# A change to a kernel

A Trainium2 kernel in raw Bass. Each change is traced through the code before it is run; then its result is given, and at the end why.

## The inputs

From the reference program:

~~~python
kernel_name = 'mk_adj_resnorm_d4_adj_512_f62af0'
~~~

The reference program's inputs, by name, type and shape:

~~~text
x: float32 [128, 64, 512]
adj: float32 [128, 64, 64]
L0_gnn_Wv: float32 [512, 512]
L0_gnn_bv: float32 [512]
L0_gnn_aw: float32 [1024, 1]
L0_gnn_ab: float32 [1]
L0_gnn_Wk: float32 [3, 512, 512]
L0_gnn_bk: float32 [3, 512]
L1_gnn_W1: float32 [512, 512]
L1_gnn_b1: float32 [512]
L1_gnn_W2: float32 [512, 512]
L1_gnn_b2: float32 [512]
L1_gnn_W3: float32 [512, 512]
L1_gnn_b3: float32 [512]
L2_gnn_Wq_w: float32 [512, 512]
L2_gnn_Wq_b: float32 [512]
L2_gnn_Wk_w: float32 [512, 512]
L2_gnn_Wk_b: float32 [512]
L2_gnn_Wv_w: float32 [512, 512]
L2_gnn_Wv_b: float32 [512]
L3_gnn_W_qk: float32 [128, 512]
L3_gnn_W_v: float32 [512, 512]
~~~

## The kernel

This version passes the check below. Parts that the changes do not touch are left out, as marked.

~~~python
from contextlib import ExitStack
import concourse.bass as bass
from concourse import mybir
F32 = mybir.dt.float32
F32R = mybir.dt.float32r
ALU = mybir.AluOpType
ACT = mybir.ActivationFunctionType
AX = mybir.AxisListType
H, L = 0, 1
PASSES = ((H, H), (H, L), (L, H))
P = 128
LAYERS = 4
LN_EPS = 1e-5
ROWSUM_EPS = 1e-12
SLOPE = 0.2
def wait(eng, sem, count):
    if isinstance(count, int) and count <= 0:
        return
    eng.wait_ge(sem, count)
def build(nc, x, adj, Wv0, bv0, aw0, ab0, Wk0, bk0, W1, b1, W2, b2, W3, b3,
          Wq2, bq2, Wk2, bk2, Wv2, bv2, Wqk3, Wv3, out):
    graphs, N, D = x.shape
    C = D // P
    PAIRS = graphs * N // P
    E3 = Wqk3.shape[0] // 2
    SCALE3 = float(E3) ** -0.5
    HALVES = (slice(0, N), slice(N, P))
    assert 2 * N == P and D == 512 and 2 * E3 == P and PAIRS > 2 * LAYERS - 2
    x_pairs = x.rearrange("(t g) n d -> t (g n) d", g=2)
    out_pairs = out.rearrange("(t g) n d -> t (g n) d", g=2)
    adj_pairs = adj.rearrange("(t g) i j -> t (g i) j", g=2)
    adj_graphs = adj.rearrange("(t g) i j -> t g i j", g=2)
    with ExitStack() as ctx:
        def sb(name, shape, dt=F32):
            return ctx.enter_context(nc.sbuf_tensor(name, shape, dt))
        def sem(name):
            return ctx.enter_context(nc.semaphore(name))
        EDGE = ROW = 2
# ... lines 39 to 47 left out
        with ExitStack() as early:
            aw_all, bv_all, *bias_hops = (early.enter_context(nc.sbuf_tensor(n, [P, w, D], F32)) for n, w in
                                          (("aw_all", 2), ("bv_all", 1), ("bias_hop1", 1), ("bias_hop2", 1)))
        w_v3 = sb("w_v3", [P, 2, C, D + 2 * E3], F32R)
        ident = sb("ident", [P, P])
        same_graph = sb("same_graph", [P, P])
        node_ident = sb("node_ident", [P, N])
        bias_hop, bias_gcn1, bias_gcn2, bias_gcn3, bias_key2, bias_v2 = (
            sb(f"bias_{n}", [P, D]) for n in ("hop", "gcn1", "gcn2", "gcn3", "key2", "v2"))
        cols = sb("cols", [P, 96])
        used_cols = [0]
        def col(n=1):
            used_cols[0] += n
            return cols[:, used_cols[0] - n:used_cols[0]]
        edge_const = col()
        row_const = col()
        minus_half = col()
        pad = col()
        x0_in = sb("x0_in", [P, D])
        adj0 = sb("adj0", [P, N])
        SLOTS = 5
        with ExitStack() as staging:
            def stage(name, shape, dt=F32):
                return staging.enter_context(nc.sbuf_tensor(name, shape, dt))
            raw = [stage(f"raw{i}", [P, C, D]) for i in range(SLOTS)]
            ones = stage("ones", [P, P])
            bq_col = stage("bq_col", [P, C])
            bk_col = stage("bk_col", [P, C])
            bq_wide = stage("bq_wide", [P, C, P])
            edge_raw = stage("edge_raw", [P, C, 2])
            row_raw = stage("row_raw", [P, C, 2])
            ab_all = stage("ab_all", [P, 1])
            sums = stage("sums", [P, 3])
        x0T = sb("x0T", [P, 2, C, P], F32R)
        hop_y = sb("hop_y", [P, 2, D], F32R)
        work3 = sb("work3", [P, 2, N])
        edge0, diag0 = work3[:, 0, :], work3[:, 1, :]
        diag3 = diag0
        trans0 = sb("trans0", [P, P])
        trans0T = sb("trans0T", [P, 2, P], F32R)
        x1 = sb("x1", [P, D])
        x0_res = sb("x0_res", [P, D])
        hidden1 = query2 = x0_res
        node1 = sb("node1", [P, 2, D], F32R)
        feat1 = sb("feat1", [P, 2, C, P], F32R)
        adj_blocks = sb("adj_blocks", [P, 2, P])
        adjT = sb("adjT", [P, 2, 2, P], F32R)
        x2 = sb("x2", [P, D])
        x2T = sb("x2T", [P, 2, C, P], F32R)
        value2 = sb("value2", [P, 2, D], F32R)
        adj2 = sb("adj2", [P, N])
        attn2 = sb("attn2", [P, N])
        probs2 = sb("probs2", [P, P])
        probs2T = sb("probs2T", [P, 2, P], F32R)
        x3 = sb("x3", [P, D])
        x3T = sb("x3T", [P, 2, C, P], F32R)
        query2T = x3T
        q3 = sb("q3", [P, E3])
        k3 = sb("k3", [P, 2, E3], F32R)
        sum_of = [x0_res, x1, x2, x3]
        norm_of = [x0_res, x2, x3, x3]
        edge_i = col()
        rowsum0, inv0 = col(), col()
        rowbias2 = col()
        rowsum2, inv2 = col(), col()
        w3, max3, exp3, sum3, inv3, gate3 = col(), col(), col(), col(), col(), col()
        stats = [col(6) for _ in range(LAYERS)]
        moments = [col(2) for _ in range(LAYERS)]
        var_eps = [col() for _ in range(LAYERS)]
        rstd = [col() for _ in range(LAYERS)]
        shift = {l: col() for l in (0, 3)}
        SETUP_GROUPS = C + 3 + 2 * C + 1
        BANK = 512
        bank = [ctx.enter_context(nc.psum_tensor(f"bank{i}", [P, BANK], F32)) for i in range(4)]
        pair_a = ctx.enter_context(nc.psum_tensor("pair_a", [P, 2 * BANK], F32))
        pair_b = ctx.enter_context(nc.psum_tensor("pair_b", [P, 2 * BANK], F32))
        hop1_ps, mid_ps, turn_ps, gcn_ps = (b[:] for b in bank)
        banks = [b[:] for b in bank] + [pair_a[:, 0:BANK], pair_a[:, BANK:], pair_b[:, 0:BANK], pair_b[:, BANK:]]
        LEAD_A, LEAD_B = D // 2, (D + 2 * E3) // 2
        junk = pair_b[:, BANK:]
        wide_a = pair_a[:, BANK - LEAD_A:BANK - LEAD_A + D + EDGE]
        wide_b = pair_b[:, BANK - LEAD_B:BANK - LEAD_B + D + 2 * E3]
        edge_bc_ps = pair_a[:, BANK:BANK + N]
        adjT_ps = pair_a[:, 0:2 * P]
        queryT_ps = pair_a[:, 0:BANK]
        scores_ps = pair_a[:, BANK:BANK + 2 * P].rearrange("p (a n) -> p a n", a=2)
        mix_ps = pair_b[:, 0:BANK]
        nbr3_ps = pair_b[:, 2 * BANK - 3 * N:2 * BANK - N].rearrange("p (a n) -> p a n", a=2)
        w3_bc_ps = pair_b[:, 2 * BANK - N:2 * BANK]
        s_slot = [sem(f"slot{i}") for i in range(SLOTS)]
        s_vec_loaded = sem("vec_loaded")
        VECTORS = 6
        s_bias_loaded = sem("bias_loaded")
        BIASES = 7
        s_pool_const = sem("pool_const")
        s_pool_lo = sem("pool_lo")
        s_dve_setup = sem("dve_setup")
        PLAIN_SLOT = ((3, 16), (4, 16), (2, 32), (3, 32), (4, 32), (2, 48))
        ON_POOL = 2
        s_plain_hi = sem("plain_hi")
        s_plain_lo = sem("plain_lo")
        s_edge_used = sem("edge_used")
        s_small_ready = sem("small_ready")
        s_group = sem("setup_group")
        s_group_hi = sem("setup_group_hi")
        s_group_out = sem("setup_group_out")
        s_setup_dve = sem("setup_dve_done")
        names = """
            x0_loaded res_loaded adj0_loaded blocks_loaded adj2_loaded out_stored
            x0T_mm x0T_hi x0T_lo hop2_mm diag0 edge_i edge_bc_mm edge_sum edge_lrelu edge_exp
            alpha0 den0 inv0 trans0 trans0T_mm trans0T_hi trans0T_lo y2_hi y2_lo
            hop12_mm y1_hi y1_lo hop0_mm hop_mm hop_bias
            adjT_mm adjT_hi adjT_lo x1_bias x2_bias turn1_mm feat_hi feat_lo support_mm node_hi node_lo gcn_mm hidden1
            x2T_mm x2T_hi x2T_lo query_mm query2 queryT_mm queryT_hi queryT_lo value_mm value_hi value_lo
            scores_mm rowbias2 scores2 exp2 attn2 inv2 probs2 probs2T_mm probs2T_hi probs2T_lo mix_mm
            x3T_mm x3T_hi x3T_lo value3_mm q3 k3_hi k3_lo nbr3_mm w3 diag3 w3_bc_mm
            max3 neg3 exp3_all exp3 inv3 gate3
        """.split()
# ... lines 166 to 171 left out
        s_shift = {l: sem(f"shift{l}") for l in shift}
        s_x = [sem(f"x{l + 1}") for l in range(LAYERS)]
        class Step:
            def __init__(self, t):
                self.t = t
            def on(self, layer):
                return not isinstance(self.t, int) or 0 <= self.t - layer < PAIRS
            def now(self, layer):
                n = self.t - layer + 1
                return max(0, min(n, PAIRS)) if isinstance(n, int) else n
            def before(self, layer):
                n = self.t - layer
                return max(0, min(n, PAIRS)) if isinstance(n, int) else n
            def pair_follows(self):
                return not isinstance(self.t, int) or self.t < PAIRS - 1
            def blocks_follow(self):
                return not isinstance(self.t, int) or self.t < PAIRS + LAYERS - 2
        def run_steps(eng, body):
            for t in range(LAYERS):
                body(Step(t))
            with eng.Fori(LAYERS, PAIRS - 1) as t:
                body(Step(t))
            for t in range(PAIRS - 1, PAIRS + LAYERS - 1):
                body(Step(t))
        block = ctx.enter_context(nc.Block())
        @block.sync
        def _(sp):
            sp.dma_start(bq_col[:], bq2.rearrange("(c p) -> p c", p=P), allow_slow_non_contiguous=True) \
                .then_inc(s_vec_loaded, 16)
            sp.dma_start(bk_col[:], bk2.rearrange("(c p) -> p c", p=P), allow_slow_non_contiguous=True) \
                .then_inc(s_vec_loaded, 16)
            def load(i):
                w, slot, free, count = matrices[i]
                if free is not None:
                    sp.wait_ge(free, count)
                dst = raw[slot][:, 0, :] if w.shape[0] == P else raw[slot][:]
                src = w if w.shape[0] == P else w.rearrange("(c p) n -> p c n", p=P)
                sp.dma_start(dst, src).then_inc(s_slot[slot], 16)
            matrices = [(Wq2, 0, None, 0), (Wk2, 1, None, 0), (Wv0, 2, None, 0), (Wk0[1], 3, None, 0),
                        (Wk0[2], 4, None, 0), (Wk0[0], 2, s_edge_used, 1), (W1, 3, s_plain_lo, 1),
                        (W2, 4, s_plain_lo, 2), (W3, 2, s_plain_lo, 3), (Wv2, 0, s_group, C + 2),
                        (Wv3, 1, s_group, C + 2), (Wqk3, 3, s_plain_lo, 4)]
            load(0)
            load(1)
            def row(v):
                return v.rearrange("(a n) -> a n", a=1)
            for i in range(2):
                sp.dma_start(aw_all[:, i, :], aw0[i * D:(i + 1) * D].rearrange("n b -> b n").broadcast_to([P, D])) \
                    .then_inc(s_vec_loaded, 16)
            sp.dma_start(bv_all[:, 0, :], row(bv0).broadcast_to([P, D])).then_inc(s_vec_loaded, 16)
            sp.dma_start(ab_all[:], row(ab0).broadcast_to([P, 1])).then_inc(s_vec_loaded, 16)
            load(2)
            load(3)
            for dst, b in ((bias_hop[:], bk0[0]), (bias_hops[0][:, 0, :], bk0[1]), (bias_hops[1][:, 0, :], bk0[2]), (bias_gcn1[:], b1),
                           (bias_gcn2[:], b2), (bias_gcn3[:], b3), (bias_v2[:], bv2)):
                sp.dma_start(dst, row(b).broadcast_to([P, D])).then_inc(s_bias_loaded, 16)
            sp.dma_start(x0_in[:], x_pairs[0]).then_inc(s["x0_loaded"], 16)
            sp.dma_start(adj0[:], adj_pairs[0]).then_inc(s["adj0_loaded"], 16)
            for i in range(4, len(matrices)):
                load(i)
            sp.wait_ge(s_setup_dve, 1)
            sp.wait_ge(s_pool_lo, ON_POOL)
            sp.wait_ge(s_group, SETUP_GROUPS)
            sp.wait_ge(s_pool_const, 3)
            def body(st):
                t = st.t
                nxt = Step(t + 1)
                if st.blocks_follow():
                    wait(sp, s["adjT_mm"], t)
                    for slot, layer in ((0, 1), (1, 3)):
                        if nxt.on(layer):
                            for g in range(2):
                                sp.dma_start(adj_blocks[HALVES[g], slot, HALVES[g]],
                                             adj_graphs[t + 1 - layer, g]).then_inc(s["blocks_loaded"], 16)
                if st.pair_follows():
                    wait(sp, s["x0T_mm"], st.now(0))
                    sp.dma_start(x0_in[:], x_pairs[t + 1]).then_inc(s["x0_loaded"], 16)
                    wait(sp, s["alpha0"], st.now(0))
                    sp.dma_start(adj0[:], adj_pairs[t + 1]).then_inc(s["adj0_loaded"], 16)
                if nxt.on(2):
                    wait(sp, s["attn2"], st.now(2))
                    sp.dma_start(adj2[:], adj_pairs[t - 1]).then_inc(s["adj2_loaded"], 16)
                if st.on(0):
                    wait(sp, s["turn1_mm"], 3 * st.now(1))
                    wait(sp, s["x1_bias"], st.now(1))
                    wait(sp, s["queryT_mm"], st.now(2))
                    sp.dma_start(x0_res[:], x_pairs[t]).then_inc(s["res_loaded"], 16)
                if st.on(3):
                    sp.wait_ge(s_x[3], st.now(3))
                    sp.dma_start(out_pairs[t - 3], x3[:]).then_inc(s["out_stored"], 16)
            run_steps(sp, body)
            sp.wait_ge(s["out_stored"], 16 * PAIRS)
        @block.gpsimd
        def _(pool):
            nc.gpsimd.memset(ident[:], 0.0).then_inc(s_pool_const, 1)
            pool.wait_ge(s_pool_const, 1)
            nc.gpsimd.affine_select(out=ident[:], in_=ident[:], compare_op=ALU.not_equal, fill=1.0,
                                    base=0, pattern=[[-1, P]], channel_multiplier=1).then_inc(s_pool_const, 1)
            nc.gpsimd.memset(minus_half, -0.5)
            for i in range(len(plain) - ON_POOL, len(plain)):
                w = plain[i]
                pool.wait_ge(s_plain_hi, i + 1)
                nc.gpsimd.tensor_tensor(w[:, L, :, 0:D], raw[PLAIN_SLOT[i][0]][:], w[:, H, :, 0:D].bitcast(F32),
                                        ALU.subtract).then_inc(s_pool_lo, 1)
            pool.wait_ge(s_setup_dve, 1)
            pool.wait_ge(s_pool_lo, ON_POOL)
            pool.wait_ge(s_group, SETUP_GROUPS)
            nc.gpsimd.memset(trans0[:], 0.0)
            nc.gpsimd.memset(probs2[:], 0.0)
            nc.gpsimd.memset(adj_blocks[:], 0.0).then_inc(s_pool_const, 1)
            pool.wait_ge(s_bias_loaded, 16 * BIASES)
            def inv_std(layer, count):
                pool.wait_ge(s_vareps[layer], count)
                nc.gpsimd.tensor_tensor(rstd[layer], var_eps[layer], minus_half, ALU.pow).then_inc(s_rstd[layer], 1)
            def body(st):
                n0, n1, n2, n3 = (st.now(l) for l in range(LAYERS))
                if st.on(1):
                    pool.wait_ge(s_x[0], n1)
                    wait(pool, s_x[1], st.before(1))
                    nc.gpsimd.tensor_tensor(x1[:], x0_res[:], bias_gcn3[:], ALU.add).then_inc(s["x1_bias"], 1)
                if st.on(2):
                    pool.wait_ge(s["x2T_mm"], n2)
                    nc.gpsimd.tensor_tensor(x2[:], x2[:], bias_v2[:], ALU.add).then_inc(s["x2_bias"], 1)
                for layer, count in ((3, n3), (2, n2), (0, n0), (1, n1)):
                    if st.on(layer):
                        inv_std(layer, count)
            run_steps(pool, body)
        def blocks_wait(eng, st):
            if isinstance(st.t, int):
                loads = 2 * (min(st.t + 1, PAIRS) + max(0, min(st.t - 1, PAIRS)))
            else:
                loads = 2 * (2 * st.t)
            eng.wait_ge(s["blocks_loaded"], 16 * loads)
        @block.tensor
        def _(pe):
            mm = nc.tensor.matmul
            group = [0]
            def begin():
                if group[0] >= 8:
                    pe.wait_ge(s_group_out, group[0] - 7)
                if group[0] == 7:
                    pe.wait_ge(s_edge_used, 1)
                group[0] += 1
                return banks[(group[0] - 1) % 8]
            pe.wait_ge(s_slot[0], 16)
            pe.wait_ge(s_slot[1], 16)
            pe.wait_ge(s_small_ready, 1)
# ... lines 319 to 355 left out
            def turn(dst, src):
                for c in range(C):
                    last = nc.tensor.transpose(dst[:, c * P:(c + 1) * P], src[:, c * P:(c + 1) * P], ident[:])
                return last
            def rows_times(dst, xT, w, chunks=range(C), stop=True):
                for c in chunks:
                    for i, (a, b) in enumerate(PASSES):
                        last = mm(dst, xT[:, a, c, :], w[:, b, c, :], start=c == 0 and i == 0,
                                  stop=stop and c == C - 1 and i == 2)
                return last
            def rows_times_wide(dst, xT, w, lead, stop=True):
                for c in range(C):
                    for i, (a, b) in enumerate(PASSES):
                        for part in (slice(0, lead), slice(lead, dst.shape[1])):
                            last = mm(dst[:, part], xT[:, a, c, :], w[:, b, c, part], start=c == 0 and i == 0,
                                      stop=stop and c == C - 1 and i == 2)
                return last
            def mix(dst, mT, y, start=True, stop=True):
                for i, (a, b) in enumerate(PASSES):
                    last = mm(dst, mT[a], y[:, b], start=start and i == 0, stop=stop and i == 2)
                return last
            def high_low(t):
                return [t[:, H], t[:, L]]
            def support(count, w):
                pe.wait_ge(s["feat_hi"], count)
                pe.wait_ge(s["feat_lo"], count)
                rows_times(gcn_ps, feat1, w).then_inc(s["support_mm"], 1)
            def aggregate(count):
                pe.wait_ge(s["node_hi"], count)
                pe.wait_ge(s["node_lo"], count)
                mix(gcn_ps, [adjT[:, a, 0, :] for a in (H, L)], node1).then_inc(s["gcn_mm"], 1)
            def turn_hidden(count):
                pe.wait_ge(s["hidden1"], count)
                turn(gcn_ps, hidden1).then_inc(s["turn1_mm"], 1)
            def turn_x0(count):
                pe.wait_ge(s["x0_loaded"], 16 * count)
                turn(turn_ps, x0_in).then_inc(s["x0T_mm"], 1)
            def begin_hop1(count):
                pe.wait_ge(s["x0T_hi"], count)
                pe.wait_ge(s["x0T_lo"], count)
                rows_times(hop1_ps, x0T, w_hop1, chunks=range(C - 1), stop=False)
            def body(st):
                zero, one, two, three = (st.on(l) for l in range(LAYERS))
                n0, n1, n2, n3 = (st.now(l) for l in range(LAYERS))
                p0, p1, p2, p3 = (st.before(l) for l in range(LAYERS))
                if zero:
                    rows_times(hop1_ps, x0T, w_hop1, chunks=range(C - 1, C), stop=False)
                if three:
                    pe.wait_ge(s_x[2], n3)
                    wait(pe, s["x0T_lo"], n0)
                    turn(turn_ps, x3).then_inc(s["x3T_mm"], 1)
                if one:
                    pe.wait_ge(s_x[0], n1)
                    wait(pe, s_sum[1], p1)
                    turn(gcn_ps, x0_res).then_inc(s["turn1_mm"], 1)
                if zero:
                    wait(pe, s["adjT_lo"], st.t)
                    wait(pe, s["exp2"], p2)
                    rows_times_wide(wide_a, x0T, w_hop2, LEAD_A).then_inc(s["hop2_mm"], 1)
                if two:
                    pe.wait_ge(s_x[1], n2)
                    wait(pe, s_sum[0], p0)
                    turn(mid_ps, x2).then_inc(s["x2T_mm"], 1)
                if one:
                    support(3 * p1 + 1, w_gcn1)
                if zero:
                    pe.wait_ge(s["diag0"], n0)
                    pe.wait_ge(s["edge_i"], n0)
                    pe.wait_ge(s["y2_lo"], n0)
                    mm(edge_bc_ps, same_graph[:], diag0[:], start=True, stop=True).then_inc(s["edge_bc_mm"], 1)
                if three:
                    pe.wait_ge(s["x3T_hi"], n3)
                    pe.wait_ge(s["x3T_lo"], n3)
                    wait(pe, s_sum[2], p2)
                    rows_times_wide(wide_b, x3T, w_v3, LEAD_B).then_inc(s["value3_mm"], 1)
                if one:
                    aggregate(3 * p1 + 1)
                if two:
                    pe.wait_ge(s["x2T_hi"], n2)
# ... lines 435 to 437 left out
                    rows_times_wide(wide_a, x2T, w_qk2, LEAD_A).then_inc(s["query_mm"], 1)
                if one:
                    turn_hidden(2 * p1 + 1)
                if three:
                    pe.wait_ge(s["q3"], n3)
                    pe.wait_ge(s["k3_hi"], n3)
# ... lines 444 to 450 left out
                if two:
                    rows_times(mid_ps, x2T, w_v2).then_inc(s["value_mm"], 1)
                if three:
                    pe.wait_ge(s["diag3"], n3)
                    mm(w3_bc_ps, same_graph[:], diag3[:], start=True, stop=True).then_inc(s["w3_bc_mm"], 1)
                if one:
                    support(3 * p1 + 2, w_gcn2)
                if two:
                    pe.wait_ge(s["query2"], n2)
# ... lines 460 to 466 left out
                if zero:
# ... lines 468 to 470 left out
                    rows_times(mid_ps, x0T, w_hop0, chunks=range(1), stop=False)
                if one:
                    aggregate(3 * p1 + 2)
                if two:
                    pe.wait_ge(s["queryT_hi"], n2)
# ... lines 476 to 480 left out
                if zero:
                    rows_times(mid_ps, x0T, w_hop0, chunks=range(1, 2), stop=False)
                if one:
                    turn_hidden(2 * p1 + 2)
                if zero:
                    rows_times(mid_ps, x0T, w_hop0, chunks=range(2, C), stop=False).then_inc(s["hop0_mm"], 1)
# ... lines 487 to 495 left out
                if st.blocks_follow():
# ... lines 497 to 502 left out
                    last.then_inc(s["adjT_mm"], 1)
                if st.pair_follows():
                    wait(pe, s["probs2T_lo"], n2)
                    wait(pe, s["trans0T_lo"], n0)
                    wait(pe, s["x3T_lo"], n3)
                    turn_x0(st.t + 2)
                if two:
# ... lines 510 to 514 left out
                    mix(mix_ps, high_low(probs2T), value2).then_inc(s["mix_mm"], 1)
                if one:
                    support(3 * p1 + 3, w_gcn3)
                if st.pair_follows():
                    begin_hop1(st.t + 2)
                if one:
                    aggregate(3 * p1 + 3)
            turn_x0(1)
            begin_hop1(1)
            run_steps(pe, body)
        @block.scalar
        def _(act):
            def copy(dst, src):
                return nc.scalar.activation(dst, src, ACT.Copy)
            for i, w in enumerate(plain):
                slot, count = PLAIN_SLOT[i]
                act.wait_ge(s_slot[slot], count)
                copy(w[:, H, :, 0:D], raw[slot][:]).then_inc(s_plain_hi, 1)
            act.wait_ge(s_plain_lo, 1)
            group = 0
            for dst in ([w_qk2[:, H, c, 0:D] for c in range(C)] + [None] * 3
# ... lines 536 to 538 left out
                if dst is None:
                    continue
                act.wait_ge(s_group, group)
                src = banks[(group - 1) % 8]
                if group == SETUP_GROUPS:
                    src = src.rearrange("p (c n) -> p c n", c=C)
                copy(dst, src).then_inc(s_group_hi, 1)
            act.wait_ge(s_setup_dve, 1)
            act.wait_ge(s_pool_lo, ON_POOL)
            def chunks(ps):
                return ps.rearrange("p (c n) -> p c n", c=C)
            def high(dst, src, ready, ready_count, done):
                act.wait_ge(ready, ready_count)
                copy(dst, src).then_inc(done, 1)
            def turn_x0(count):
                act.wait_ge(s["x0T_mm"], count)
                wait(act, s["hop0_mm"], count - 1)
                copy(x0T[:, H], chunks(turn_ps)).then_inc(s["x0T_hi"], 1)
            def feat_high(count, function=ACT.Relu):
                wait(act, s["support_mm"], count - 1)
                act.wait_ge(s["turn1_mm"], count)
                nc.scalar.activation(feat1[:, H], chunks(gcn_ps), function).then_inc(s["feat_hi"], 1)
            def normalise(l, count):
                act.wait_ge(s_shift[l], count)
                nc.scalar.activation(norm_of[l][:], sum_of[l][:], ACT.Identity, bias=shift[l], scale=rstd[l]) \
                    .then_inc(s_x[l], 1)
            def node_high(count):
                wait(act, s["gcn_mm"], count - 1)
                high(node1[:, H], gcn_ps, s["support_mm"], count, s["node_hi"])
            def body(st):
                zero, one, two, three = (st.on(l) for l in range(LAYERS))
                n0, n1, n2, n3 = (st.now(l) for l in range(LAYERS))
                p0, p1, p2, p3 = (st.before(l) for l in range(LAYERS))
                if three:
                    wait(act, s["scores_mm"], p2)
                    high(x3T[:, H], chunks(turn_ps), s["x3T_mm"], n3, s["x3T_hi"])
                if one:
                    feat_high(3 * p1 + 1, ACT.Copy)
                if zero:
                    wait(act, s["hop_mm"], p0)
                    high(hop_y[:, H], wide_a[:, 0:D], s["hop2_mm"], n0, s["y2_hi"])
                if two:
                    wait(act, s["scores_mm"], p2)
                    high(x2T[:, H], chunks(mid_ps), s["x2T_mm"], n2, s["x2T_hi"])
                if one:
                    node_high(3 * p1 + 1)
                if zero:
                    act.wait_ge(s["edge_lrelu"], n0)
                    nc.scalar.activation(edge0[:], edge0[:], ACT.Exp).then_inc(s["edge_exp"], 1)
                if three:
                    wait(act, s["w3"], p3)
                    act.wait_ge(s["value3_mm"], n3)
                    copy(q3[:], wide_b[:, D:D + E3]).then_inc(s["q3"], 1)
                    wait(act, s["nbr3_mm"], p3)
                    copy(k3[:, H], wide_b[:, D + E3:]).then_inc(s["k3_hi"], 1)
                if one:
                    feat_high(3 * p1 + 2)
                if zero:
                    wait(act, s["hop_mm"], p0)
                    high(trans0T[:, H], turn_ps[:, 0:P], s["trans0T_mm"], n0, s["trans0T_hi"])
                if two:
                    wait(act, s["mix_mm"], p2)
                    high(value2[:, H], mid_ps, s["value_mm"], n2, s["value_hi"])
                if three:
                    act.wait_ge(s["neg3"], n3)
                    nc.scalar.activation(work3[:, 0, :], w3_bc_ps, ACT.Exp, bias=max3,
                                         accum_out=sum3).then_inc(s["exp3_all"], 1)
                    nc.scalar.activation(exp3, w3, ACT.Exp, bias=max3).then_inc(s["exp3"], 1)
                if one:
                    node_high(3 * p1 + 2)
                if two:
                    wait(act, s["value3_mm"], n3)
                    high(query2T[:, H], chunks(queryT_ps), s["queryT_mm"], n2, s["queryT_hi"])
                if zero:
                    high(hop_y[:, H], hop1_ps, s["hop12_mm"], n0, s["y1_hi"])
                if two:
                    act.wait_ge(s["scores2"], n2)
                    nc.scalar.activation(attn2[:], attn2[:], ACT.Exp, bias=rowbias2).then_inc(s["exp2"], 1)
                if one:
                    feat_high(3 * p1 + 3)
                if two:
                    wait(act, s["mix_mm"], p2)
                    high(probs2T[:, H], turn_ps[:, 0:P], s["probs2T_mm"], n2, s["probs2T_hi"])
                if st.pair_follows():
                    turn_x0(st.t + 2)
                if three:
                    normalise(3, n3)
                if one:
                    node_high(3 * p1 + 3)
                if zero:
                    normalise(0, n0)
                if st.blocks_follow():
                    wait(act, s["gcn_mm"], 3 * n1)
                    wait(act, s["nbr3_mm"], n3)
                    act.wait_ge(s["adjT_mm"], st.t + 1)
                    copy(adjT[:, H], adjT_ps.rearrange("p (a n) -> p a n", a=2)).then_inc(s["adjT_hi"], 1)
            turn_x0(1)
            run_steps(act, body)
        @block.vector
        def _(dve):
            setup_step = [0]
            def link(ins):
                setup_step[0] += 1
                ins.then_inc(s_dve_setup, 1)
                dve.wait_ge(s_dve_setup, setup_step[0])
            ve = nc.vector
            ve.memset(ones[:], 1.0)
            ve.memset(same_graph[:], 0.0)
            link(ve.memset(row_raw[:], 0.0))
            for g in HALVES:
                ve.memset(same_graph[g, g], 1.0)
            dve.wait_ge(s_vec_loaded, 16 * VECTORS)
            dve.wait_ge(s_pool_const, 2)
            for c in range(C):
                ve.tensor_scalar(bq_wide[:, c, :], ones[:], bq_col[:, c:c + 1], None, ALU.mult)
            link(ve.tensor_tensor_reduce(out=junk[:, 0:C], in0=bq_col[:], in1=bk_col[:], scale=1.0, scalar=0.0,
                                         op0=ALU.mult, op1=ALU.add, accum_out=sums[:, 0:1]))
            ve.tensor_tensor(node_ident[:], ident[:, 0:N], ident[:, N:P], ALU.add).then_inc(s_small_ready, 1)
            for a in range(2):
                last = ve.tensor_tensor_reduce(out=junk, in0=bv_all[:, 0, :], in1=aw_all[:, a, :], scale=1.0, scalar=0.0,
                                               op0=ALU.mult, op1=ALU.add, accum_out=sums[:, 1 + a:2 + a])
                link(last)
            dve.wait_ge(s_slot[2], 16)
            for c in range(C):
                for a in range(2):
                    link(ve.tensor_tensor_reduce(out=junk, in0=raw[2][:, c, :], in1=aw_all[:, a, :], scale=1.0,
                                                 scalar=0.0, op0=ALU.mult, op1=ALU.add,
                                                 accum_out=edge_raw[:, c, a:a + 1]))
            link(ve.tensor_copy(w_hop2[:, H, :, D:], edge_raw[:]))
            ve.tensor_tensor(w_hop2[:, L, :, D:], edge_raw[:], w_hop2[:, H, :, D:].bitcast(F32), ALU.subtract) \
                .then_inc(s_edge_used, 1)
            link(ve.tensor_tensor(edge_const, sums[:, 1:2], sums[:, 2:3], ALU.add))
            link(ve.tensor_tensor(edge_const, edge_const, ab_all[:], ALU.add))
            dve.wait_ge(s_bias_loaded, 16 * BIASES)
            for b in bias_hops:
                link(ve.tensor_tensor(bias_hop[:], bias_hop[:], b[:, 0, :], ALU.add))
            for i, w in enumerate(plain[:-ON_POOL]):
                dve.wait_ge(s_plain_hi, i + 1)
                slot = PLAIN_SLOT[i][0]
                ve.tensor_tensor(w[:, L, :, 0:D], raw[slot][:], w[:, H, :, 0:D].bitcast(F32), ALU.subtract) \
                    .then_inc(s_plain_lo, 1)
            highs = 0
            for group, w in enumerate([(w_qk2, c) for c in range(C)] + [None] * 3
                                      + [(w_v2, c) for c in range(C)] + [(w_v3, c) for c in range(C)]
                                      + [(w_v3, None)]):
                src = banks[group % 8]
                if w:
# ... lines 686 to 711 left out
            def chunks(ps):
                return ps.rearrange("p (c n) -> p c n", c=C)
            def low(dst, src, high, hi_done, hi_count, done):
                dve.wait_ge(hi_done, hi_count)
                ve.tensor_tensor(dst, src, high.bitcast(F32), ALU.subtract).then_inc(done, 1)
            def feat_low(count):
                dve.wait_ge(s["feat_hi"], count)
                ve.scalar_tensor_tensor(out=feat1[:, L], in0=chunks(gcn_ps), scalar=0.0, in1=feat1[:, H].bitcast(F32),
                                        op0=ALU.max, op1=ALU.subtract).then_inc(s["feat_lo"], 1)
            def hidden(gcn_count, bias, query_count):
                dve.wait_ge(s["gcn_mm"], gcn_count)
                wait(dve, s["turn1_mm"], gcn_count)
                wait(dve, s["queryT_mm"], query_count)
                ve.tensor_tensor(hidden1[:], gcn_ps, bias[:], ALU.add).then_inc(s["hidden1"], 1)
            def node_low(count):
                low(node1[:, L], gcn_ps, node1[:, H], s["node_hi"], count, s["node_lo"])
            def diagonal_blocks(dst, src, scale, done):
                for g in HALVES:
                    last = ve.tensor_scalar(dst[g, g], src[g, :], scale[g, :], None, ALU.mult)
                last.then_inc(done, 1)
            def statistics(l, count):
                dve.wait_ge(s_sum[l], count)
                ve.bn_stats(stats[l], sum_of[l][:]).then_inc(s_stats[l], 1)
            def moments_of(l):
                ve.bn_aggr(moments[l], stats[l]).then_inc(s_moments[l], 1)
            def add_eps(l, count):
                dve.wait_ge(s_moments[l], count)
                ve.tensor_scalar(var_eps[l], moments[l][:, 1:2], LN_EPS, None, ALU.add).then_inc(s_vareps[l], 1)
            def normalise(l, count):
                dve.wait_ge(s_rstd[l], count)
                ve.tensor_scalar(norm_of[l][:], sum_of[l][:], moments[l][:, 0:1], rstd[l], ALU.subtract, ALU.mult) \
                    .then_inc(s_x[l], 1)
            def shift_of(l, count):
                dve.wait_ge(s_rstd[l], count)
                ve.scalar_tensor_tensor(out=shift[l], in0=moments[l][:, 0:1], scalar=-1.0, in1=rstd[l],
                                        op0=ALU.mult, op1=ALU.mult).then_inc(s_shift[l], 1)
            def turn_x0(count):
                wait(dve, s["hop0_mm"], count - 1)
                low(x0T[:, L], chunks(turn_ps), x0T[:, H], s["x0T_hi"], count, s["x0T_lo"])
            def body(st):
                zero, one, two, three = (st.on(l) for l in range(LAYERS))
                n0, n1, n2, n3 = (st.now(l) for l in range(LAYERS))
                p0, p1, p2, p3 = (st.before(l) for l in range(LAYERS))
                if one:
                    low(feat1[:, L], chunks(gcn_ps), feat1[:, H], s["feat_hi"], 3 * p1 + 1, s["feat_lo"])
                if three:
                    low(x3T[:, L], chunks(turn_ps), x3T[:, H], s["x3T_hi"], n3, s["x3T_lo"])
                if zero:
                    low(hop_y[:, L], wide_a[:, 0:D], hop_y[:, H], s["y2_hi"], n0, s["y2_lo"])
                    wait(dve, s["edge_bc_mm"], p0)
                    wait(dve, s["w3_bc_mm"], p3)
                    ve.tensor_scalar(diag0[:], node_ident[:], wide_a[:, D:D + 1], None, ALU.mult) \
                        .then_inc(s["diag0"], 1)
                    ve.tensor_tensor(edge_i, wide_a[:, D + 1:D + 2], edge_const, ALU.add).then_inc(s["edge_i"], 1)
                if two:
                    low(x2T[:, L], chunks(mid_ps), x2T[:, H], s["x2T_hi"], n2, s["x2T_lo"])
                if one:
                    node_low(3 * p1 + 1)
                if zero:
                    dve.wait_ge(s["edge_bc_mm"], n0)
                    dve.wait_ge(s["edge_i"], n0)
                    wait(dve, s["exp3_all"], p3)
                    ve.tensor_scalar(edge0[:], edge_bc_ps, edge_i, None, ALU.add).then_inc(s["edge_sum"], 1)
                    dve.wait_ge(s["edge_sum"], n0)
# ... lines 776 to 787 left out
                    diagonal_blocks(trans0, edge0, inv0, s["trans0"])
                if three:
                    low(k3[:, L], wide_b[:, D + E3:], k3[:, H], s["k3_hi"], n3, s["k3_lo"])
                if one:
                    dve.wait_ge(s["x1_bias"], n1)
                    hidden(3 * p1 + 1, bias_gcn1, p2)
                if two:
                    dve.wait_ge(s["query_mm"], n2)
                    wait(dve, s["exp2"], p2)
                    ve.tensor_tensor(rowbias2, wide_a[:, D:D + 1], row_const, ALU.add).then_inc(s["rowbias2"], 1)
                if one:
                    feat_low(3 * p1 + 2)
                if three:
                    dve.wait_ge(s["nbr3_mm"], n3)
                    dve.wait_ge(s["q3"], n3)
                    wait(dve, s["trans0"], n0)
                    wait(dve, s["exp3_all"], p3)
                    wait(dve, s["exp3"], p3)
                    wait(dve, s["w3_bc_mm"], p3)
                    wait(dve, s["edge_bc_mm"], n0)
                    q_twice = q3[:].rearrange("p (a n) -> p a n", a=1).broadcast_to([P, 2, E3])
# ... lines 809 to 814 left out
                if two:
                    wait(dve, s["turn1_mm"], 3 * p1 + 2 if one else 3 * n1)
                    ve.tensor_tensor(query2[:], wide_a[:, 0:D], bias_key2[:], ALU.add).then_inc(s["query2"], 1)
                if two:
                    low(value2[:, L], mid_ps, value2[:, H], s["value_hi"], n2, s["value_lo"])
                if three:
                    dve.wait_ge(s["w3_bc_mm"], n3)
                    ve.reduce_max(max3, w3_bc_ps, AX.X).then_inc(s["max3"], 1)
                    dve.wait_ge(s["max3"], n3)
                    ve.tensor_scalar(max3, max3, -1.0, None, ALU.mult).then_inc(s["neg3"], 1)
                if one:
                    node_low(3 * p1 + 2)
                if two:
                    low(query2T[:, L], chunks(queryT_ps), query2T[:, H], s["queryT_hi"], n2, s["queryT_lo"])
                if one:
                    hidden(3 * p1 + 2, bias_gcn2, n2)
                if two:
                    dve.wait_ge(s["scores_mm"], n2)
                    wait(dve, s["probs2"], p2)
                    for g in HALVES:
                        last = ve.tensor_reduce(attn2[g, :], scores_ps[g, :, g].rearrange("p a n -> p n a"), AX.X, ALU.add)
                    last.then_inc(s["scores2"], 1)
                if zero:
                    low(hop_y[:, L], hop1_ps, hop_y[:, H], s["y1_hi"], n0, s["y1_lo"])
                if three:
                    dve.wait_ge(s["exp3_all"], n3)
                    ve.reciprocal(inv3, sum3).then_inc(s["inv3"], 1)
                    dve.wait_ge(s["inv3"], n3)
                    dve.wait_ge(s["exp3"], n3)
                    ve.tensor_tensor(gate3, exp3, inv3, ALU.mult).then_inc(s["gate3"], 1)
                if two:
                    dve.wait_ge(s["exp2"], n2)
                    dve.wait_ge(s["adj2_loaded"], 16 * n2)
                    ve.tensor_tensor_reduce(out=attn2[:], in0=attn2[:], in1=adj2[:], scale=1.0, scalar=0.0,
                                            op0=ALU.mult, op1=ALU.add, accum_out=rowsum2).then_inc(s["attn2"], 1)
                    dve.wait_ge(s["attn2"], n2)
                    ve.reciprocal(inv2, rowsum2).then_inc(s["inv2"], 1)
                    dve.wait_ge(s["inv2"], n2)
                    wait(dve, s["probs2T_mm"], p2)
                    diagonal_blocks(probs2, attn2, inv2, s["probs2"])
                if three:
                    dve.wait_ge(s["gate3"], n3)
                    dve.wait_ge(s["value3_mm"], n3)
                    ve.scalar_tensor_tensor(out=x3[:], in0=wide_b[:, 0:D], scalar=gate3, in1=x3[:], op0=ALU.mult,
                                            op1=ALU.add).then_inc(s_sum[3], 1)
                if two:
                    low(probs2T[:, L], turn_ps[:, 0:P], probs2T[:, H], s["probs2T_hi"], n2, s["probs2T_lo"])
                if three:
                    statistics(3, n3)
                if one:
                    feat_low(3 * p1 + 3)
                if three:
                    dve.wait_ge(s_stats[3], n3)
                    ve.memset(pad, 0.0)
                    moments_of(3)
                    add_eps(3, n3)
                if st.pair_follows():
                    turn_x0(st.t + 2)
                if zero:
                    dve.wait_ge(s["hop_mm"], n0)
                    ve.tensor_tensor(mid_ps, mid_ps, bias_hop[:], ALU.add).then_inc(s["hop_bias"], 1)
                if two:
                    dve.wait_ge(s["mix_mm"], n2)
                    dve.wait_ge(s["x2_bias"], n2)
                    ve.tensor_tensor(x2[:], mix_ps, x2[:], ALU.add).then_inc(s_sum[2], 1)
                if zero:
                    dve.wait_ge(s["hop_bias"], n0)
                    dve.wait_ge(s["res_loaded"], 16 * n0)
                    ve.scalar_tensor_tensor(out=x0_res[:], in0=mid_ps, scalar=0.0, in1=x0_res[:], op0=ALU.max,
                                            op1=ALU.add).then_inc(s_sum[0], 1)
                if three:
                    shift_of(3, n3)
                if two:
                    statistics(2, n2)
                if zero:
                    statistics(0, n0)
                if two:
                    dve.wait_ge(s_stats[2], n2)
                if zero:
                    dve.wait_ge(s_stats[0], n0)
                if zero or two:
                    ve.memset(pad, 0.0)
                if two:
                    moments_of(2)
                if zero:
                    moments_of(0)
                if two:
                    add_eps(2, n2)
                if zero:
                    add_eps(0, n0)
                if one:
                    node_low(3 * p1 + 3)
                if two:
                    wait(dve, s["out_stored"], 16 * n3)
                    normalise(2, n2)
                if zero:
                    shift_of(0, n0)
                if one:
                    dve.wait_ge(s["gcn_mm"], 3 * n1)
                    dve.wait_ge(s["x1_bias"], n1)
                    ve.tensor_tensor(x1[:], gcn_ps, x1[:], ALU.add).then_inc(s_sum[1], 1)
                if st.blocks_follow():
                    low(adjT[:, L], adjT_ps.rearrange("p (a n) -> p a n", a=2), adjT[:, H],
                        s["adjT_hi"], st.t + 1, s["adjT_lo"])
                if one:
                    statistics(1, n1)
                    dve.wait_ge(s_stats[1], n1)
                    ve.memset(pad, 0.0)
                    moments_of(1)
                    add_eps(1, n1)
                    wait(dve, s_x[2], n2)
                    normalise(1, n1)
            turn_x0(1)
            run_steps(dve, body)
_INS = ['x', 'adj', 'L0_gnn_Wv', 'L0_gnn_bv', 'L0_gnn_aw', 'L0_gnn_ab', 'L0_gnn_Wk', 'L0_gnn_bk',
        'L1_gnn_W1', 'L1_gnn_b1', 'L1_gnn_W2', 'L1_gnn_b2', 'L1_gnn_W3', 'L1_gnn_b3',
        'L2_gnn_Wq_w', 'L2_gnn_Wq_b', 'L2_gnn_Wk_w', 'L2_gnn_Wk_b', 'L2_gnn_Wv_w', 'L2_gnn_Wv_b',
        'L3_gnn_W_qk', 'L3_gnn_W_v']
def kernel(**inputs):
    import numpy as _np
    import concourse.bacc as _bacc
    from concourse import mybir as _mybir
    from concourse.bass_utils import run_bass_kernel_spmd as _run
    nc = _bacc.Bacc("TRN2", target_bir_lowering=False, num_devices=1)
    arrays, args = {}, []
    for name in _INS:
        a = _np.ascontiguousarray(inputs[name])
        arrays[f"in_{name}_dram"] = a
        args.append(nc.dram_tensor(f"in_{name}_dram", a.shape, _mybir.dt.from_np(a.dtype), kind="ExternalInput").ap())
    args.append(nc.dram_tensor("out_0_dram", inputs["x"].shape, _mybir.dt.float32, kind="ExternalOutput").ap())
    build(nc, *args)
    r = _run(nc, [arrays], core_ids=[0])
    return r.results[0]["out_0_dram"]
~~~

## The check

Each version is built for the chip and then run in the instruction-level simulator with its race detector on. The run must end, and the outputs must be finite and agree with the reference within bounds. A version can fail by a data race, a semaphore race, a deadlock, NaN or inf, wrong values, a read of memory that it has not written, or a refusal by the build. The simulator fills memory that was never written with NaN and refuses most reads of bytes that still belong to an earlier tile.

## Change 1, to the kernel above

~~~diff
--- before.py
+++ after.py
@@ -105,7 +105,7 @@
         q3 = sb("q3", [P, E3])
         k3 = sb("k3", [P, 2, E3], F32R)
         sum_of = [x0_res, x1, x2, x3]
-        norm_of = [x0_res, x2, x3, x3]
+        norm_of = [x0_res, x2, x3, x0_in]
         edge_i = col()
         rowsum0, inv0 = col(), col()
         rowbias2 = col()
@@ -245,6 +245,7 @@
                                              adj_graphs[t + 1 - layer, g]).then_inc(s["blocks_loaded"], 16)
                 if st.pair_follows():
                     wait(sp, s["x0T_mm"], st.now(0))
+                    wait(sp, s["out_stored"], 16 * st.before(3))
                     sp.dma_start(x0_in[:], x_pairs[t + 1]).then_inc(s["x0_loaded"], 16)
                     wait(sp, s["alpha0"], st.now(0))
                     sp.dma_start(adj0[:], adj_pairs[t + 1]).then_inc(s["adj0_loaded"], 16)
@@ -258,7 +259,7 @@
                     sp.dma_start(x0_res[:], x_pairs[t]).then_inc(s["res_loaded"], 16)
                 if st.on(3):
                     sp.wait_ge(s_x[3], st.now(3))
-                    sp.dma_start(out_pairs[t - 3], x3[:]).then_inc(s["out_stored"], 16)
+                    sp.dma_start(out_pairs[t - 3], norm_of[3][:]).then_inc(s["out_stored"], 16)
             run_steps(sp, body)
             sp.wait_ge(s["out_stored"], 16 * PAIRS)
         @block.gpsimd
@@ -621,10 +622,12 @@
                     high(probs2T[:, H], turn_ps[:, 0:P], s["probs2T_mm"], n2, s["probs2T_hi"])
                 if st.pair_follows():
                     turn_x0(st.t + 2)
-                if three:
+                if one:
+                    node_high(3 * p1 + 3)
+                if three:
+                    if st.pair_follows():
+                        act.wait_ge(s["x0T_mm"], st.t + 2)
                     normalise(3, n3)
-                if one:
-                    node_high(3 * p1 + 3)
                 if zero:
                     normalise(0, n0)
                 if st.blocks_follow():
@@ -888,6 +891,8 @@
                     statistics(2, n2)
                 if zero:
                     statistics(0, n0)
+                if one:
+                    node_low(3 * p1 + 3)
                 if two:
                     dve.wait_ge(s_stats[2], n2)
                 if zero:
@@ -902,10 +907,8 @@
                     add_eps(2, n2)
                 if zero:
                     add_eps(0, n0)
-                if one:
-                    node_low(3 * p1 + 3)
-                if two:
-                    wait(dve, s["out_stored"], 16 * n3)
+                if two:
+                    wait(dve, s_x[3], n3)
                     normalise(2, n2)
                 if zero:
                     shift_of(0, n0)
~~~

### Trace

1. The hunks in order.
- `norm_of[3]` changes from `x3` to `x0_in`, so layer 3's normalised rows go to the [128, 512] F32 input buffer.
- SP: `wait(sp, s["out_stored"], 16 * st.before(3))` is added before the `x0_in` load.
- SP: the output store reads `norm_of[3][:]`, that is `x0_in`.
- ACT: `node_high(3 * p1 + 3)` moves ahead of `normalise(3, n3)`, which gains `act.wait_ge(s["x0T_mm"], st.t + 2)` when a pair follows.
- DVE: `node_low(3 * p1 + 3)` moves up, before the `s_stats[2]` wait.
- DVE: the wait on `out_stored` 16*n3 before `normalise(2)` becomes a wait on `s_x[3]` n3.

2. Who uses `x0_in` in step t? SP loads pair t+1 after `x0T_mm` >= t+1. PE's `turn_x0(st.t + 2)` waits `x0_loaded` 16*(t+2), reads it and raises `x0T_mm` to t+2. ACT then writes it in `normalise(3)`, SP stores it, and step t+1's load overwrites it.

3. Does the load in step t+1 follow the store of step t? At t=3 the store raises `out_stored` to 16. At t=4 `before(3)` is 1, so the load waits 16. At t=5 it waits 32. In the loop `before` is the expression t-3, and `16 * (t-3)` is a count of the kind already used in `16 * n3`. One store is in flight at each wait, so 16 means landed, as the Trainium skill's DMA page requires. Closed.

4. Does ACT's write follow the transpose? At t=3, `x0T_mm` >= 5 is the increment of `turn_x0(5)`, whose last transpose completes after the earlier ones, since matmuls complete in order by the TensorE page. The load of pair 4 landed before that, because PE waited for it. In the last steps t >= PAIRS-1 no load follows; the final `x0T_mm` is PAIRS, reached in step PAIRS-2, and ACT's `turn_x0` in that step waited for it. Closed.

5. Does any DMA into `x0_in` run between ACT's write and SP's store? SP's order in step t is load, then store waiting `s_x[3]` n3; the next load comes behind both. Successive ACT writes need the preceding store finished: at t the wait for `x0T_mm` t+2 goes through `x0_loaded` t+2, issued after `out_stored` 16*(t-3). At t = PAIRS-1 no load exists. Step PAIRS-1's `normalise(3)` writes `x0_in` with pair PAIRS-4, while step PAIRS-2's store of pair PAIRS-5 reads `x0_in`. What orders them?

6. The tail on ACT: before `normalise(3)` at t=PAIRS-1 it has only `s_shift[3]`, from DVE's `shift_of(3)`, which follows `s_rstd[3]`. DVE formerly waited `out_stored` 16*n3 before `normalise(2)`; now it waits `s_x[3]`. SP's `res_loaded` at t=PAIRS-1 is issued before that step's store but after the earlier one; issue order does not establish completion. `s_x[3]` marks the ACT write, not the store. The last printed waits on `out_stored` are SP's load wait, absent for t >= PAIRS-1, and the final 16*PAIRS.

7. Could another chain carry it? SP's blocks, `adj2` and `res` loads wait other semaphores, none `out_stored`. Omitted lines 435-514 are PE; lines 776-814 are DVE edge and layer 3 scoring. No printed line there shows an `out_stored` wait, and the old code needed only the DVE one, for `x3`. Thus from t=PAIRS-1 to PAIRS+2, four writes of `x0_in` overlap reads by stores with no ordering. A full step likely separates them in time, yet the detector wants an ordering.

8. Deadlock question: ACT waits `x0T_mm` t+2 at a point after its own `turn_x0(st.t + 2)`, whose first line waits the same count. The added wait is therefore already met. DVE's moved `node_low` needs `node_hi`, and ACT's `node_high` needs `support_mm` 3*p1+3, from `feat_hi/lo`, issued earlier on both engines. ACT's `normalise(3)` needs `shift_of(3)`, which precedes the new `node_low` on DVE; `node_high` needs nothing behind it. No cycle.

9. `x3` itself: DVE's `normalise(2)` rewrites x3 after ACT read it, closed by `s_x[3]` n3, as ACT alone reads `x3` last. PE's `turn(turn_ps, x3)` follows `s_x[2]`. Shape, dtype and bias operands of the activation are unchanged.

10. Weighing: the steady loop holds by the load's wait, but the steps without a load leave ACT's write of `x0_in` unordered with the preceding store's read. The forecast is a data race on `x0_in` near step PAIRS-1, before any value could be compared.

Verdict before the run: it fails with a data race (chance of passing: 10 in 100).

### Result

The version failed with a data race.

~~~text
RaceCondition: Single-core race (core 0)
WRITE(x0_in) without proper synchronization with prior op READ(x0_in) that updates out_stored to 1008, but this WRITE only waited on out_stored >= 992. The prior op is SDMA packets on HWDGE queue of SP (qSPDynamicHW) engines 0,1,2,3,4,5,6,7,8,9,10,11,12,13,14,15 (#599 on engine 0).
Prior Instruction I-237 :  SP DMACopy wait:S[x4]>=63 out=[dt.float32@out_0_dram_set+4063232:[[512, 128], [1, 512]]] in=[dt.float32@x0_in_set:[[512, 128], [1, 512]]] queue=qSPDynamicHW mode=Copy oob_is_err=True cce_op=AluOpType.bypass single_packet=False ant_dge_precooked=True  update:S[out_stored]+=16
Current Instruction I-2560 : ACT Activation wait:S[shift3]>=64 out=[dt.float32@x0_in_set:[[512, 128], [1, 512]]] in=[dt.float32@x3_set:[[512, 128], [1, 512]], dt.float32@cols_set+57:[[96, 128], [1, 1]], dt.float32@cols_set+55:[[96, 128], [1, 1]], 0] func=ActivationFunctionType.Identity  update:S[x4]++1
~~~

## Trying a fix

Steps 5 and 6 found it. The write with shift3 >= 64 is step t=66; the store waiting x4 >= 63 and raising out_stored to 1008 is step 65's, so 992 is one store short. At step 66, where no input load carries that wait, ACT needs 16*p3 = 1008.

~~~diff
--- before.py
+++ after.py
@@ -628,4 +628,6 @@
                     if st.pair_follows():
                         act.wait_ge(s["x0T_mm"], st.t + 2)
+                    else:
+                        wait(act, s["out_stored"], 16 * p3)
                     normalise(3, n3)
                 if zero:
~~~

With PAIRS = 64 the tail waits are 960, 976, 992 and 1008, each covering the store before the write. That store needs only the preceding step's x4, so no cycle appears. The next store waits for the write, so its increment is ordered after the new wait. Steps with a load keep their chain through x0T_mm. The race came in the final step, which leaves little for a hidden fault, except wrong values. Chance of passing: 93 in 100.

The patched version passed the check.

The pass confirms the missing wait and shows no second fault; the patched version was not run on a chip. The patch cures the race and keeps the change. Of its four waits, the one at step 66 closes the reported gap. The forecast's "needs only the preceding step's x4" is false: that store also stands behind SP's earlier waits in its step, such as `adjT_mm`; still no cycle.

## Why change 1 failed

A DMA's read of its source is over for certain once its full increment has arrived, by the Trainium skill's DMA page; `s_x[3]` counts ACT's write. Before change 1, DVE's wait for `out_stored` 16*n3 at step 65 covered this store. Without it nothing holds ACT back on a chip either: harm is possible, though a full step of delay makes it unlikely (not run).

The trace in hindsight. Steps 5 and 6 decided it: after step 62 there is no `x0_in` load, hence no further `out_stored` wait ahead of ACT's writes, and `s_x[3]` marks the write.

Step 7, "four writes of `x0_in` overlap reads by stores with no ordering", is false: only step 66's. At step 63 DVE waits `res_loaded` before `shift_of(3)`, and that load stands behind step 62's store on the same queue. Within one ring a later packet's write comes after an earlier packet's read. The message shows the store's packets on engines 0 to 15, and by the Trainium skill's DMA page a load of 128 rows also uses all 16, so that load's completion covers the store's read. Steps 64 and 65 are likely covered by adjacency loads through `mix_mm`, partly in left-out lines; the message's 992 fits. Step 6 was wrong to set `res_loaded` aside with "issue order does not establish completion": DVE waits for that load's completion, not for its issue.

Step 10, "near step PAIRS-1", is false: the race is at step 66, PAIRS+2. Its "the steps without a load leave ACT's write of `x0_in` unordered" is too wide for the same reason as step 7.

Neither run raised a deadlock, in keeping with step 8. The patched version's waits at steps 63 to 65 repeat order that was likely there already.

To carry over. When a buffer is reused for output and its protection rides on the next input load, check the drain steps where no load is issued. Each write there must be ordered after the preceding store's read, by a wait on the store's completion or by another chain that covers that read.
